# A change to a kernel

A Trainium2 kernel in raw Bass. Each change is traced through the code before it is run; then its result is given, and at the end why.

## The inputs

The reference program's inputs, by name, type and shape:

~~~text
x: float32 [8, 256, 256]
ctx_1024: float32 [8, 120, 256]
L0_xattn_Wq: float32 [256, 512]
L0_xattn_Wkv: float32 [256, 1024]
L0_xattn_null_kv: float32 [2, 64]
L0_xattn_ln_q_g: float32 [512]
L0_xattn_ln_q_b: float32 [512]
L0_xattn_ln_out_g: float32 [512]
L0_xattn_ln_out_b: float32 [512]
L0_xattn_Wout: float32 [512, 256]
L0_ffn_norm_weight: float32 [256]
L0_ffn_router_w: float32 [8, 256]
L0_ffn_router_b: float32 [8]
L0_ffn_fc1_w: float32 [8, 1024, 256]
L0_ffn_fc1_b: float32 [8, 1024]
L0_ffn_fc2_w: float32 [8, 256, 1024]
L0_ffn_fc2_b: float32 [8, 256]
~~~

## The kernel

This version passes the check below. Parts that the changes do not touch are left out, as marked.

~~~python
from contextlib import ExitStack
import concourse.bass as bass
from concourse import mybir
ALU = mybir.AluOpType
ACT = mybir.ActivationFunctionType
AX = mybir.AxisListType
F32 = mybir.dt.float32
F32R = mybir.dt.float32r
BF16 = mybir.dt.bfloat16
I32 = mybir.dt.int32
U32 = mybir.dt.uint32
P = 128
EPS = 1e-5
TOP_BIT = 30
FAR = 999.0
def steps(eng, n, stages, between=None):
    lag = max(l for l, _ in stages)
    head = lag + 2
    pairs = (n - max(0, *(-l for l, _ in stages)) - head) // 2
    def step(i):
        for l, stage in stages:
            if 0 <= i - l < n:
                stage(i - l, (i - l) % 2, (i - l) // 2)
    for i in range(head):
        step(i)
    if between:
        between()
    if pairs > 1:
        with eng.Fori(0, pairs) as j:
            for h in range(2):
                for l, stage in stages:
                    first = head + h - l
                    stage(2 * j + first, first % 2, j + first // 2)
    else:
        pairs = 0
    for i in range(head + 2 * pairs, n + lag):
        step(i)
def at_least(eng, sem, value):
    if isinstance(value, int) and value <= 0:
        return
    eng.wait_ge(sem, value)
def wait_apart(eng, sem, value, passes):
    at_least(eng, sem, value)
    if not isinstance(value, int):
        eng.sem_inc(passes)
def xattn_experts(nc, a, out, xn_dram):
    NB, NX, H = 8, 256, 256
    M = a["ctxT"].shape[-1]
    M1 = M + 1
    INNER = a["wq"].shape[-1]
    HEADS, HD = 8, INNER // 8
    C = INNER // P
    KH = H // P
    T = NB * NX
    NT = T // P
    E = a["w1T"].shape[0]
    FF = a["w1T"].shape[-1]
    FC = FF // P
    CAP = T // E
    CS = CAP // P
    ET = E * NT
    assert ET == P and CS == 2
    ctx = ExitStack()
    with ctx:
        def sb(name, shape, dt=F32):
            return ctx.enter_context(nc.sbuf_tensor(name, shape, dt))
        attention = ExitStack()
        def sba(name, shape, dt=F32):
            return attention.enter_context(nc.sbuf_tensor(name, shape, dt))
        def pb(name):
            return ctx.enter_context(nc.psum_tensor(name, [P, 512], F32))
        def sem(name):
            return ctx.enter_context(nc.semaphore(name))
        def sem2(name):
            return [sem(name + "_even"), sem(name + "_odd")]
        const = sb("const", [P, 5, P])
        ident, upper, group, before, ones = (const[:, i, :] for i in range(5))
        constb = sb("constb", [P, 4, P], BF16)
        identb, upperb, groupb, beforeb = (constb[:, i, :] for i in range(4))
        slots = sb("slots", [P, CAP])
        slotsb = sb("slotsb", [P, CAP], BF16)
        tokid = sb("tokid", [P, ET, 2])
        go = sb("go", [P, C])
        bo = sb("bo", [P, C])
        bout = sb("bout", [P, H])
        nw = sb("nw", [P, KH])
        rw = sb("rw", [P, KH, E])
        rb = sb("rb", [P, E])
        b1 = sb("b1", [P, E, FC])
        b2 = sb("b2", [P, E, H])
        nullk = sb("nullk", [P, C])
        nnullk = sb("nnullk", [P, C])
        mhalf = sb("mhalf", [P, 2])
        stat1 = sb("stat1", [P, 2, 6])
        mv1 = sb("mv1", [P, 2, 2])
        var1 = sb("var1", [P, 2, 1])
        r1 = sb("r1", [P, 2, 1])
        nm1 = sb("nm1", [P, 2, 1])
        x1 = sb("x1", [P, 2, H])
        xn = sb("xn", [P, 2, H])
        logit = sb("logit", [P, E, NT])
        lmax = sb("lmax", [P, NT])
        lsum = sb("lsum", [P, NT])
        lrec = sb("lrec", [P, NT])
        prob = sb("prob", [P, E, NT])
        probT = sb("probT", [P, P])
        hits = sb("hits", [P, 3, P], BF16)
        count = sb("count", [P, 3])
        passed = sb("passed", [P, 3])
        digit = sb("digit", [P, 1])
        digiti = sb("digiti", [P, 1], I32)
        weight = sb("weight", [P, 3])
        trial = sb("trial", [P, 2, 4], I32)
        more = sb("more", [P, TOP_BIT // 2, 4], I32)
        mask = sb("mask", [P, 2, P], BF16)
        maskT = sb("maskT", [P, 2, P], BF16)
        rows = sb("rows", [P, 2])
        rowsb = sb("rowsb", [P, 2, P], BF16)
        slotg = sb("slotg", [P, P])
        slote = sb("slote", [P, P])
        slot = sb("slot", [P, P])
        gate = sb("gate", [P, E, NT])
        gsum = sb("gsum", [P, NT])
        grec = sb("grec", [P, NT])
        gres = sb("gres", [P, ET])
        list5 = sb("list5", [P, ET, 5], BF16)
        ghm = sb("ghm", [P, 2, CS])
        ge = sb("ge", [P, 2, CS])
        listed = sb("listed", [P, 2, CS, 5])
        idx = sb("idx", [P, 2, CS], I32)
        w1 = sb("w1", [P, KH, FF])
        w2 = sb("w2", [P, FC, H])
        w1_hi = sb("w1_hi", [P, 2, KH, FF], F32R)
        w1_lo = sb("w1_lo", [P, 2, KH, FF], F32R)
        w2_hi = sb("w2_hi", [P, 2, FC, H], F32R)
        w2_lo = sb("w2_lo", [P, 2, FC, H], F32R)
        wk = sba("wk", [P, KH, INNER])
        wv = sba("wv", [P, KH, INNER])
        wq = sba("wq", [P, KH, INNER])
        wo = sba("wo", [P, C, H])
        bow = sba("bow", [P, C, P])
        gq = sba("gq", [P, INNER])
        bq = sba("bq", [P, INNER])
        wqsum = sba("wqsum", [P, KH])
        wqmean = sba("wqmean", [P, KH])
        cT = sba("cT", [P, 2, KH, M])
        nkmax0 = sba("nkmax0", [P, 2, C])
        nkmax = sba("nkmax", [P, 2, C])
        nulld = sba("nulld", [P, 2, C])
        kexp = sba("kexp", [P, 2, C, M1])
        ksum = sba("ksum", [P, 2, C])
        krec = sba("krec", [P, 2, C])
        keT = sba("keT", [M1, INNER])
        vs = sba("vs", [M1, 2, INNER])
        kv = sba("kv", [P, NB, C, P])
        xT = sba("xT", [P, 2, KH, P])
        xs = sba("xs", [P, 2, H])
        xr = sba("xr", [P, 2, H])
        statx = sba("statx", [P, 2, 6])
        squares = sba("squares", [P, 2, INNER], BF16)
        sumsq = sba("sumsq", [P, 2, 1])
        stato = sba("stato", [P, 2, 6])
        mvx = sba("mvx", [P, 2, 2])
        mvo = sba("mvo", [P, 2, 2])
        epsx = sba("epsx", [P, 2, 1])
        varq = sba("varq", [P, 2, 1])
        varo = sba("varo", [P, 2, 1])
        rq = sba("rq", [P, 2, 1])
        ro = sba("ro", [P, 2, 1])
        zq = sba("zq", [P, 2, INNER])
        nqmax = sba("nqmax", [P, 2, HEADS])
        qsum = sba("qsum", [P, 2, HEADS])
        qrec = sba("qrec", [P, 2, HEADS])
        qT = sba("qT", [P, INNER])
        os_ = sba("os", [P, 2, INNER])
        oT = sba("oT", [P, INNER])
        xnT = sba("xnT", [P, H])
        attention.close()
        onehot = sb("onehot", [P, NT, CAP], BF16)
        xe = sb("xe", [P, 2, CS, H])
        xeT_hi = sb("xeT_hi", [P, KH, CAP], F32R)
        xeT_lo = sb("xeT_lo", [P, KH, CAP], F32R)
        hm = sb("hm", [P, FC, CAP])
        hm_hi = sb("hm_hi", [P, FC, CAP], F32R)
        hm_lo = sb("hm_lo", [P, FC, CAP], F32R)
        yb = sb("yb", [P, 2, CS, H])
        ys = sb("ys", [P, 2, CS, H])
        bank = [pb(f"bank{i}") for i in range(8)]
        s_in = sem("s_in")
# ... lines 190 to 243 left out
        s_rank = sem("s_rank")
        s_sel = sem("s_sel")
        s_oh = sem("s_oh")
        s_il = sem("s_il")
        s_idx = sem("s_idx")
# ... lines 249 to 251 left out
        s_w1 = sem("s_w1")
        s_w2 = sem("s_w2")
        s_w1h = sem("s_w1h")
        s_w2h = sem("s_w2h")
        s_w1l = sem("s_w1l")
        s_w2l = sem("s_w2l")
# ... lines 258 to 260 left out
        s_hml = sem("s_hml")
        s_y = sem("s_y")
        s_yb = sem("s_yb")
        s_ys = sem("s_ys")
        s_sc = sem2("s_sc")
        s_pass_dve, s_pass_pool, s_pass_sp = sem("s_pass_dve"), sem("s_pass_pool"), sem("s_pass_sp")
        G = FC // 2
        def quarter(w, p, j):
            w = w[:] if p is None else w[:, p]
            rows, cols = w.shape[1], w.shape[2]
            if rows == KH:
                return w[:, j // 2, (j % 2) * (cols // 2):(j % 2 + 1) * (cols // 2)]
            return w[:, 2 * j:2 * j + 2, :]
        def bcast(ap, n):
            return ap.rearrange("(a n) -> a n", a=1).to_broadcast([P, n])
        PREP_BIAS = 1 + C
        PREP_GAIN = PREP_BIAS + 3 * KH + 1 + C
        PREP_DONE = PREP_GAIN + 1 + C + KH
        CONSTS = 8
        SM_PROB = 5
        ROUNDS = TOP_BIT // 2
        masks = bank[4][:, :].bitcast(BF16)
        SEL_RANKS, SEL_DONE = 2, 14
        def bit_counted(k):
            return 2 + 6 * k + 3
        BIT_MASKS = bit_counted(ROUNDS - 1) + 5
        early = ((wk[:], a["wk"]), (nullk[:], a["nullk"]), (wv[:], a["wv"]), (const[:], a["const"]))
# ... lines 288 to 294 left out
        def _(sp):
            def ctx_load(b, p, r):
                wait_apart(sp, s_v, b - 1, s_pass_sp)
                sp.dma_start(cT[:, p], a["ctxT"][b]).then_inc(s_ctx[p], 16)
            def w_load(e, p, r):
                wait_apart(sp, s_w1l, 4 * e, s_pass_sp)
                sp.dma_start(w1[:], a["w1T"][e]).then_inc(s_w1, 16)
                wait_apart(sp, s_w2l, 4 * e, s_pass_sp)
                sp.dma_start(w2[:], a["w2T"][e]).then_inc(s_w2, 16)
            def x_load(t, p, r):
                wait_apart(sp, s_eps, 3 * (t - 1), s_pass_sp)
                wait_apart(sp, s_q, t - 1, s_pass_sp)
                sp.dma_start(xT[:, p], a["xT"][r][:, :, p * P:(p + 1) * P]).then_inc(s_x[p], 16)
                sp.dma_start(xs[:, p], a["x"][r][p * P:(p + 1) * P, :]).then_inc(s_x[p], 16)
            ctx_load(0, 0, 0)
            for dst, src in early:
                sp.dma_start(dst, src).then_inc(s_in, 16)
            for p in range(2):
                sp.dma_start(vs[M:M1, p, :], a["nullv"]).then_inc(s_null, 16)
            ctx_load(1, 1, 0)
            for dst, src in middle:
                sp.dma_start(dst, src).then_inc(s_mid, 16)
            for t in range(2):
                x_load(t, t, 0)
            for dst, src in late:
                sp.dma_start(dst, src).then_inc(s_late, 16)
            w_load(0, 0, 0)
            steps(sp, NB - 2, [(0, lambda b, p, r: ctx_load(b + 2, p, r + 1))])
            def xr_load(t, p, r):
                wait_apart(sp, s_x1, t - 1, s_pass_sp)
                sp.dma_start(xr[:, p], a["x"][r][p * P:(p + 1) * P, :]).then_inc(s_xr[p], 16)
            def x_store(t, p, r):
                sp.wait_ge(s_x1, t + 1)
                sp.dma_start(out[r][p * P:(p + 1) * P, :], x1[:, p]).then_inc(s_xst[p], 16)
                sp.wait_ge(s_xn, t + 1)
                sp.dma_start(xn_dram[r][p * P:(p + 1) * P, :], xn[:, p]).then_inc(s_xst[p], 16)
            steps(sp, NT, [(0, lambda t, p, r: None if isinstance(t, int) and t < 2 else x_load(t, p, r)),
                           (3, xr_load), (6, x_store)])
            steps(sp, E - 1, [(0, lambda e, p, r: w_load(e + 1, 1 - p, r + p))])
        @block.tensor
        def _(pe):
            K, V, TK, CKV = bank[0], bank[1], bank[2], bank[3]
            mean_q, mean_o, bias_o = bank[4], bank[5], bank[6]
            def k_and_v(b, p, r):
                pe.wait_ge(s_ctx[p], 16 * (r + 1))
                at_least(pe, s_kexp, b)
                for c in range(C):
                    for k in range(KH):
                        mm = pe.matmul(K[:, c * M:(c + 1) * M], wk[:, k, c * P:(c + 1) * P], cT[:, p, k, :],
                                       start=(k == 0), stop=(k == KH - 1))
                mm.then_inc(s_k, 1)
                at_least(pe, s_vs, b)
                for k in range(KH):
                    mm = pe.matmul(V[0:M, :], cT[:, p, k, :], wv[:, k, :], start=(k == 0), stop=(k == KH - 1))
                mm.then_inc(s_v, 1)
            def k_turn(b, p, r):
                pe.wait_ge(s_kexp, b + 1)
                at_least(pe, s_keTs, b)
                for c in range(C):
                    mm = pe.transpose(TK[0:M1, c * P:(c + 1) * P], kexp[:, p, c, :], ident)
                mm.then_inc(s_keT, 1)
            def k_times_v(b, p, r):
                pe.wait_ge(s_keTs, b + 1)
                pe.wait_ge(s_vs, b + 1)
                at_least(pe, s_kv, b)
                for c in range(C):
                    mm = pe.matmul(CKV[:, c * P:(c + 1) * P], keT[:, c * P:(c + 1) * P],
                                   vs[:, p, c * P:(c + 1) * P], start=True, stop=True)
                mm.then_inc(s_ctxkv, 1)
# ... lines 364 to 379 left out
            Q, O = bank[0:2], bank[2:4]
            TQ, TO, W, X = bank[4:8]
            def queries(t, p, r):
                pe.wait_ge(s_x[p], 32 * (r + 1))
                at_least(pe, s_u, t - 1)
                for k in range(KH):
                    mm = pe.matmul(Q[p][:, :], xT[:, p, k, :], wq[:, k, :], start=(k == 0), stop=(k == KH - 1))
                mm.then_inc(s_q, 1)
            def q_turn(t, p, r):
                pe.wait_ge(s_qe, t + 1)
                at_least(pe, s_qTs, t)
                for c in range(C):
                    mm = pe.transpose(TQ[:, c * P:(c + 1) * P], zq[:, p, c * P:(c + 1) * P], ident)
                mm.then_inc(s_qT, 1)
            def attend(t, p, r):
                pe.wait_ge(s_qTs, t + 1)
                if isinstance(t, int) and t < 2:
                    pe.wait_ge(s_kv, NB)
                at_least(pe, s_os, t - 1)
                for c in range(C):
                    mm = pe.matmul(O[p][:, c * P:(c + 1) * P], qT[:, c * P:(c + 1) * P], kv[:, r, c, :],
                                   start=True, stop=True)
                mm.then_inc(s_o, 1)
            def o_turn(t, p, r):
                pe.wait_ge(s_os, t + 1)
                at_least(pe, s_oTs, t)
                for c in range(C):
                    mm = pe.transpose(TO[:, c * P:(c + 1) * P], os_[:, p, c * P:(c + 1) * P], ident)
                mm.then_inc(s_oT, 1)
            def project(t, p, r):
                pe.wait_ge(s_oTs, t + 1)
                at_least(pe, s_x1, t)
                for c in range(C):
                    mm = pe.matmul(W[:, 0:H], oT[:, c * P:(c + 1) * P], wo[:, c, :],
                                   start=(c == 0), stop=(c == C - 1))
                mm.then_inc(s_w, 1)
            def xn_turn(t, p, r):
                pe.wait_ge(s_xn, t + 1)
                at_least(pe, s_logit, t)
                for k in range(KH):
                    mm = pe.transpose(X[:, k * P:(k + 1) * P], xn[:, p, k * P:(k + 1) * P], ident)
                mm.then_inc(s_xnT, 1)
            def route(t, p, r):
                pe.wait_ge(s_xnTs, t + 1)
                for k in range(KH):
                    mm = pe.matmul(X[:, H:H + E], xnT[:, k * P:(k + 1) * P], rw[:, k, :],
                                   start=(k == 0), stop=(k == KH - 1))
                mm.then_inc(s_lg, 1)
            pe.wait_ge(s_kexp, NB)
            pe.wait_ge(s_vs, NB)
            pe.wait_ge(s_prep, PREP_DONE)
            steps(pe, NT, [(5, xn_turn), (2, q_turn), (3, o_turn), (0, queries), (2, attend), (3, project),
                           (5, route)])
            SEL = bank[0]
            pe.wait_ge(s_sm, SM_PROB)
            pe.transpose(SEL[:, 0:P], prob[:].rearrange("p e t -> p (e t)"), ident).then_inc(s_pT, 1)
            for k in range(ROUNDS):
                pe.wait_ge(s_bit, bit_counted(k))
                pe.matmul(bank[1][:, 0:3], group, count[:], start=True, stop=True).then_inc(s_cnt, 1)
            pe.wait_ge(s_bit, BIT_MASKS)
            for m in range(2):
                mm = pe.transpose(masks[:, m * P:(m + 1) * P], mask[:, m, :], identb)
            mm.then_inc(s_mT, 1)
            pe.wait_ge(s_sel, SEL_RANKS)
            pe.matmul(bank[2][:, 0:P], upperb, maskT[:, 0, :], start=True, stop=False)
            pe.matmul(bank[2][:, 0:P], rowsb[:, 0, :], beforeb, start=False, stop=True).then_inc(s_rank, 1)
            pe.matmul(bank[3][:, 0:P], upperb, maskT[:, 1, :], start=True, stop=False)
            pe.matmul(bank[3][:, 0:P], rowsb[:, 1, :], beforeb, start=False, stop=False)
            pe.matmul(bank[3][:, 0:P], rowsb[:, 0, :], groupb, start=False, stop=True).then_inc(s_rank, 1)
            LIST, XE = bank[0], bank[1]
            HB, Y = bank[2:6], bank[6:8]
            def lists(e, p, r):
                pe.wait_ge(s_oh, e + 1)
                at_least(pe, s_idx, 4 * e)
                for s in range(CS):
                    for t in range(NT):
                        mm = pe.matmul(LIST[:, 5 * s:5 * s + 5], onehot[:, t, s * P:(s + 1) * P],
                                       list5[:, e * NT + t, :],
                                       start=(t == 0), stop=(t == NT - 1))
                mm.then_inc(s_il, 1)
            def xe_turn(e, p, r):
                pe.wait_ge(s_xe[p], 32 * (r + 1))
                at_least(pe, s_xes, 2 * KH * e)
                for s in range(CS):
                    for k in range(KH):
                        mm = pe.transpose(XE[:, k * CAP + s * P:k * CAP + (s + 1) * P],
                                          xe[:, p, s, k * P:(k + 1) * P], ident)
                mm.then_inc(s_xeT, 1)
            def first(e, p, r):
                pe.wait_ge(s_xes, 2 * KH * (e + 1))
                pe.wait_ge(s_w1l, 4 * (e + 1))
                for g in range(G):
                    at_least(pe, s_hm, G * e + g - 3)
                    for f in range(2 * g, 2 * g + 2):
                        into = HB[g % 4][:, (f % 2) * CAP:(f % 2 + 1) * CAP]
                        col = slice(f * P, (f + 1) * P)
                        for k in range(KH):
                            pe.matmul(into, w1_hi[:, p, k, col], xeT_lo[:, k, :], start=(k == 0), stop=False)
                            pe.matmul(into, w1_hi[:, p, k, col], xeT_hi[:, k, :], start=False, stop=False)
                            mm = pe.matmul(into, w1_lo[:, p, k, col], xeT_hi[:, k, :], start=False,
                                           stop=(k == KH - 1))
                    mm.then_inc(s_h, 1)
            def second(s, e, p):
                at_least(pe, s_yb, CS * e + s - 1)
                for f in range(FC):
                    if s == 0 and f == 0:
                        pe.wait_ge(s_w2l, 4 * (e + 1))
                    if s == 0 and f % 2 == 0:
                        pe.wait_ge(s_hml, G * e + f // 2 + 1)
                    col = slice(s * P, (s + 1) * P)
                    pe.matmul(Y[s][:, 0:H], hm_hi[:, f, col], w2_lo[:, p, f, :], start=(f == 0), stop=False)
                    pe.matmul(Y[s][:, 0:H], hm_hi[:, f, col], w2_hi[:, p, f, :], start=False, stop=False)
                    mm = pe.matmul(Y[s][:, 0:H], hm_lo[:, f, col], w2_hi[:, p, f, :], start=False,
                                   stop=(f == FC - 1))
                mm.then_inc(s_y, 1)
            pe.wait_ge(s_sel, SEL_DONE)
            steps(pe, E, [(0, lists), (1, first), (1, lambda e, p, r: second(0, e, p)), (0, xe_turn),
                          (1, lambda e, p, r: second(1, e, p))])
        @block.vector
        def _(dve):
            K, CKV = bank[0], bank[3]
            mean_q, mean_o, bias_o = bank[4], bank[5], bank[6]
            dve.wait_ge(s_in, 16 * len(early))
            dve.tensor_scalar(nnullk[:], nullk[:], -1.0, None, ALU.mult).then_inc(s_prep, 1)
            dve.wait_ge(s_prep, 1)
            def weights():
                dve.wait_ge(s_mid, 16 * len(middle))
                for c in range(C):
                    dve.tensor_scalar(bow[:, c, :], ones, bo[:, c:c + 1], float(H), ALU.mult, ALU.mult)\
                       .then_inc(s_prep, 1)
# ... lines 510 to 517 left out
                dve.wait_ge(s_prep, PREP_BIAS + 2 * KH)
                dve.tensor_scalar(wqmean[:], wqsum[:], 1.0 / INNER, None, ALU.mult).then_inc(s_prep, 1)
                dve.wait_ge(s_prep, PREP_BIAS + 2 * KH + 1)
                for k in range(KH):
                    dve.tensor_scalar(wq[:, k, :], wq[:, k, :], wqmean[:, k:k + 1], None, ALU.subtract)\
                       .then_inc(s_prep, 1)
                dve.wait_ge(s_mean, 2)
                for c in range(C):
                    dve.tensor_scalar(wo[:, c, :], wo[:, c, :], go[:, c:c + 1], None, ALU.mult)\
                       .then_inc(s_prep, 1)
                dve.tensor_copy(bout[:], bias_o[:, 0:H]).then_inc(s_prep, 1)
                for k in range(KH):
                    dve.tensor_scalar(rw[:, k, :], rw[:, k, :], nw[:, k:k + 1], None, ALU.mult)\
                       .then_inc(s_prep, 1)
                dve.wait_ge(s_mean, 3)
# ... lines 533 to 536 left out
            def k_max(b, p, r):
                dve.wait_ge(s_k, b + 1)
                at_least(dve, s_kexp, b - 1)
                dve.tensor_reduce(nkmax0[:, p, :], K[:, 0:C * M].rearrange("q (c m) -> q c m", c=C), AX.X,
                                  ALU.max, negate=True).then_inc(s_kneg, 1)
                dve.wait_ge(s_kneg, 3 * b + 1)
                dve.tensor_tensor(nkmax[:, p, :], nkmax0[:, p, :], nnullk[:], ALU.min).then_inc(s_kneg, 1)
                dve.wait_ge(s_kneg, 3 * b + 2)
                dve.tensor_tensor(nulld[:, p, :], nkmax[:, p, :], nullk[:], ALU.add).then_inc(s_kneg, 1)
            def kv_scale(b, p, r):
                if isinstance(b, int) and b == 0:
                    dve.wait_ge(s_const, CONSTS)
                dve.wait_ge(s_kexp, b + 1)
# ... lines 550 to 563 left out
            Q, O = bank[0:2], bank[2:4]
            W, X = bank[6:8]
            heads = "q (h d) -> q h d"
            def x_stats(t, p, r):
                dve.wait_ge(s_x[p], 32 * (r + 1))
                dve.bn_stats(statx[:, p, :], xs[:, p, :]).then_inc(s_eps, 1)
                wait_apart(dve, s_eps, 3 * t + 1, s_pass_dve)
                dve.bn_aggr(mvx[:, p, :], statx[:, p, :]).then_inc(s_eps, 1)
                dve.wait_ge(s_eps, 3 * t + 2)
                dve.tensor_scalar(epsx[:, p, :], mvx[:, p, 1:2], EPS, EPS, ALU.add, ALU.mult).then_inc(s_eps, 1)
            def q_var(t, p, r):
                dve.wait_ge(s_sq, t + 1)
                dve.wait_ge(s_eps, 3 * t + 3)
                at_least(dve, s_rq, t - 1)
                dve.scalar_tensor_tensor(out=varq[:, p, :], in0=sumsq[:, p, :], scalar=1.0 / INNER,
                                         in1=epsx[:, p, :], op0=ALU.mult, op1=ALU.add).then_inc(s_var, 1)
            def q_norm(t, p, r):
                dve.wait_ge(s_rq, t + 1)
                at_least(dve, s_qT, t - 1)
                dve.scalar_tensor_tensor(out=zq[:, p, :], in0=Q[p][:, :], scalar=rq[:, p, :], in1=gq[:],
                                         op0=ALU.mult, op1=ALU.mult).then_inc(s_u, 1)
            def q_max(t, p, r):
                dve.wait_ge(s_zb, t + 1)
                at_least(dve, s_qe, t - 1)
                dve.tensor_reduce(nqmax[:, p, :], zq[:, p, :].rearrange(heads, d=HD), AX.X, ALU.max, negate=True)\
                   .then_inc(s_qmax, 1)
            def q_rec(t, p, r):
                dve.wait_ge(s_qe, t + 1)
                dve.reciprocal(qrec[:, p, :], qsum[:, p, :]).then_inc(s_qrec, 1)
            def o_scale(t, p, r):
# ... lines 594 to 604 left out
                dve.wait_ge(s_ostat, 3 * t + 2)
                dve.tensor_scalar(varo[:, p, :], mvo[:, p, 1:2], EPS, None, ALU.add).then_inc(s_ostat, 1)
            def residual(t, p, r):
                dve.wait_ge(s_w, t + 1)
# ... lines 609 to 622 left out
            def take_logits(t, p, r):
                dve.wait_ge(s_lg, t + 1)
                dve.tensor_tensor(logit[:, :, t], X[:, H:H + E],
                                  rb[:], ALU.add).then_inc(s_logit, 1)
            dve.wait_ge(s_late, 16 * len(late))
            dve.wait_ge(s_prep, PREP_DONE)
            steps(dve, NT, [(1, q_norm), (4, residual), (1, q_max), (0, x_stats), (0, q_var), (2, q_rec),
                            (2, o_scale), (5, take_logits)])
            by_tile = "q e t -> q t e"
            dve.wait_ge(s_logit, NT)
            dve.tensor_reduce(lmax[:], logit[:].rearrange(by_tile), AX.X, ALU.max).then_inc(s_sm, 1)
            dve.wait_ge(s_sm, 1)
            dve.tensor_tensor(logit[:], logit[:], lmax[:].unsqueeze(1).to_broadcast([P, E, NT]), ALU.subtract)\
               .then_inc(s_sm, 1)
            dve.wait_ge(s_lexp, 1)
# ... lines 638 to 640 left out
            dve.wait_ge(s_sm, 4)
            dve.tensor_tensor(prob[:], prob[:], lrec[:].unsqueeze(1).to_broadcast([P, E, NT]), ALU.mult)\
               .then_inc(s_sm, 1)
            dve.wait_ge(s_pT, 1)
            dve.tensor_copy(probT[:], bank[0][:, 0:P]).then_inc(s_bit, 1)
            dve.tensor_copy(trial[:, 0, :], more[:, 0, :]).then_inc(s_bit, 1)
            for k in range(ROUNDS):
# ... lines 648 to 654 left out
                                  accum_out=digit[:]).then_inc(s_bit, 1)
                dve.wait_ge(s_bit, bit_counted(k) + 1)
                dve.tensor_scalar(digiti[:], digit[:], float(1 << (TOP_BIT - 2 - 2 * k)), None, ALU.mult)\
                   .then_inc(s_bit, 1)
                dve.wait_ge(s_bit, bit_counted(k) + 2)
                step_bits = more[:, min(k + 1, TOP_BIT // 2 - 1), :]
                dve.scalar_tensor_tensor(out=nxt, in0=step_bits, scalar=digiti[:], in1=now[:, 0:1].to_broadcast([P, 4]),
                                         op0=ALU.bitwise_or, op1=ALU.bitwise_or).then_inc(s_bit, 1)
            threshold = trial[:, (TOP_BIT // 2) % 2, 0:1].bitcast(F32)
            dve.wait_ge(s_bit, bit_counted(ROUNDS - 1) + 3)
            dve.tensor_scalar(mask[:, 0, :], probT[:], threshold, 0.0, ALU.is_gt, ALU.add,
                              accum_out=rows[:, 0:1]).then_inc(s_bit, 1)
            dve.tensor_scalar(mask[:, 1, :], probT[:], threshold, 0.0, ALU.is_equal, ALU.add,
                              accum_out=rows[:, 1:2]).then_inc(s_bit, 1)
            dve.wait_ge(s_bit, BIT_MASKS)
            dve.tensor_copy(rowsb[:], rows[:].unsqueeze(2).to_broadcast([P, 2, P])).then_inc(s_sel, 1)
            dve.wait_ge(s_mT, 1)
            dve.tensor_copy(maskT[:], masks[:, 0:2 * P].rearrange("q (m n) -> q m n", m=2)).then_inc(s_sel, 1)
            dve.wait_ge(s_sel, 2)
            dve.wait_ge(s_rank, 2)
            dve.scalar_tensor_tensor(out=slotg[:], in0=bank[2][:, 0:P], scalar=-FAR, in1=maskT[:, 0, :],
                                     op0=ALU.add, op1=ALU.mult).then_inc(s_sel, 1)
            dve.scalar_tensor_tensor(out=slote[:], in0=bank[3][:, 0:P], scalar=-FAR, in1=maskT[:, 1, :],
                                     op0=ALU.add, op1=ALU.mult).then_inc(s_sel, 1)
            dve.wait_ge(s_sel, 4)
            dve.scalar_tensor_tensor(out=slot[:], in0=slotg[:], scalar=FAR, in1=slote[:],
                                     op0=ALU.add, op1=ALU.add).then_inc(s_sel, 1)
            dve.wait_ge(s_sel, 5)
            flat = gate[:].rearrange("q e t -> q (e t)")
            dve.scalar_tensor_tensor(out=flat, in0=slot[:], scalar=CAP - 0.5,
                                     in1=prob[:].rearrange("q e t -> q (e t)"),
                                     op0=ALU.is_lt, op1=ALU.mult).then_inc(s_sel, 1)
            dve.wait_ge(s_sel, 6)
            dve.tensor_reduce(gsum[:], gate[:].rearrange(by_tile), AX.X, ALU.add).then_inc(s_sel, 1)
            dve.wait_ge(s_sel, 7)
            dve.tensor_scalar(gsum[:], gsum[:], 1e-9, None, ALU.max).then_inc(s_sel, 1)
            dve.wait_ge(s_sel, 8)
            dve.reciprocal(grec[:], gsum[:]).then_inc(s_sel, 1)
            dve.wait_ge(s_sel, 9)
            dve.tensor_tensor(gate[:], gate[:], grec[:].unsqueeze(1).to_broadcast([P, E, NT]), ALU.mult)\
               .then_inc(s_sel, 1)
            dve.wait_ge(s_sel, 10)
            dve.tensor_copy(list5[:, :, 2], flat).then_inc(s_sel, 1)
            dve.wait_ge(s_sel, 11)
            dve.tensor_tensor(gres[:], flat, list5[:, :, 2], ALU.subtract).then_inc(s_sel, 1)
            dve.wait_ge(s_sel, 12)
            dve.tensor_copy(list5[:, :, 3], gres[:]).then_inc(s_sel, 1)
            dve.wait_ge(s_sel, 13)
            dve.tensor_tensor(list5[:, :, 4], gres[:], list5[:, :, 3], ALU.subtract).then_inc(s_sel, 1)
            LIST, XE, Y = bank[0], bank[1], bank[6:8]
            def one_hots(e, tiles):
                at_least(dve, s_il, e)
                for t in tiles:
                    ins = dve.tensor_scalar(onehot[:, t, :], slotsb[:], slot[:, bass.ds(e * NT + t, 1)], None,
                                            ALU.is_equal)
                if t == NT - 1:
                    ins.then_inc(s_oh, 1)
            def take_lists(e, p, r):
                dve.wait_ge(s_il, e + 1)
                at_least(dve, s_sc[p], 32 * r)
                dve.tensor_copy(listed[:, p, :, :], LIST[:, 0:5 * CS].rearrange("q (s f) -> q s f", f=5))\
                   .then_inc(s_idx, 1)
                dve.wait_ge(s_idx, 4 * e + 1)
                dve.tensor_tensor(idx[:, p, :], listed[:, p, :, 0], listed[:, p, :, 1], ALU.add).then_inc(s_idx, 1)
                dve.tensor_tensor(ghm[:, p, :], listed[:, p, :, 2], listed[:, p, :, 3], ALU.add).then_inc(s_idx, 1)
                dve.wait_ge(s_idx, 4 * e + 3)
                dve.tensor_tensor(ge[:, p, :], ghm[:, p, :], listed[:, p, :, 4], ALU.add).then_inc(s_idx, 1)
            def split_xe(e, p, r):
                dve.wait_ge(s_xeT, e + 1)
                at_least(dve, s_h, G * e)
                for k in range(KH):
                    dve.tensor_scalar(xeT_hi[:, k, :], XE[:, k * CAP:(k + 1) * CAP], nw[:, k:k + 1], None,
                                      ALU.mult).then_inc(s_xes, 1)
                for k in range(KH):
                    dve.wait_ge(s_xes, 2 * KH * e + k + 1)
                    dve.scalar_tensor_tensor(out=xeT_lo[:, k, :], in0=XE[:, k * CAP:(k + 1) * CAP],
                                             scalar=nw[:, k:k + 1], in1=xeT_hi[:, k, :].bitcast(F32),
                                             op0=ALU.mult, op1=ALU.subtract).then_inc(s_xes, 1)
            def split_hm(e, g):
                dve.wait_ge(s_hmh, G * e + g + 1)
                dve.tensor_tensor(hm_lo[:, 2 * g:2 * g + 2, :], hm[:, 2 * g:2 * g + 2, :],
                                  hm_hi[:, 2 * g:2 * g + 2, :].bitcast(F32), ALU.subtract).then_inc(s_hml, 1)
            def w1_low(e, p, r):
                if isinstance(e, int) and e < 2:
                    return
                for j in range(4):
                    dve.wait_ge(s_w1h, 4 * e + j + 1)
                    dve.tensor_tensor(quarter(w1_lo, p, j), quarter(w1, None, j),
                                      quarter(w1_hi, p, j).bitcast(F32), ALU.subtract).then_inc(s_w1l, 1)
            def add_bias(s, e, p):
                dve.wait_ge(s_y, CS * e + s + 1)
                if s == 0:
                    at_least(dve, s_ys, CS * (e - 1))
                dve.tensor_tensor(yb[:, p, s, :], Y[s][:, 0:H], b2[:, e, :], ALU.add).then_inc(s_yb, 1)
            stages = [(0, take_lists)]
            for g in range(G):
                stages += [(1, lambda e, p, r, g=g: split_hm(e, g)),
                           (-1, lambda e, p, r, g=g: one_hots(e, range(2 * g, 2 * g + 2)))]
            stages += [(1, lambda e, p, r: add_bias(0, e, p)), (-1, lambda e, p, r: one_hots(e, range(2 * G, 3 * G))),
                       (0, split_xe), (-1, lambda e, p, r: one_hots(e, range(3 * G, NT))),
                       (1, lambda e, p, r: add_bias(1, e, p)), (-1, w1_low)]
            one_hots(0, range(NT))
            steps(dve, E, stages)
        @block.scalar
        def _(act):
            K, V, TK = bank[0], bank[1], bank[2]
            def k_exp(b, p, r):
                act.wait_ge(s_kneg, 3 * (b + 1))
                at_least(act, s_keT, b - 1)
                at_least(act, s_ksum, 2 * (b - 1))
                for c in range(C):
                    act.activation(kexp[:, p, c, 0:M], K[:, c * M:(c + 1) * M], ACT.Exp,
                                   bias=nkmax[:, p, c:c + 1], accum_out=ksum[:, p, c:c + 1])
                act.activation(kexp[:, p, :, M], nulld[:, p, :], ACT.Exp).then_inc(s_kexp, 1)
            def v_copy(b, p, r):
                act.wait_ge(s_v, b + 1)
                at_least(act, s_ctxkv, b - 1)
                act.activation(vs[0:M, p, :], V[0:M, :], ACT.Copy).then_inc(s_vs, 1)
            def keT_copy(b, p, r):
                act.wait_ge(s_keT, b + 1)
                at_least(act, s_ctxkv, b)
                act.activation(keT[:], TK[0:M1, :], ACT.Copy).then_inc(s_keTs, 1)
            act.wait_ge(s_null, 32)
            steps(act, NB, [(1, keT_copy), (0, k_exp), (0, v_copy)])
            Q = bank[0:2]
            TQ, TO, W, X = bank[4:8]
            def q_squares(t, p, r):
                act.wait_ge(s_q, t + 1)
                at_least(act, s_var, t - 1)
                act.activation(squares[:, p, :], Q[p][:, :], ACT.Square, accum_out=sumsq[:, p, :]).then_inc(s_sq, 1)
            def q_exp(t, p, r):
                act.wait_ge(s_qmax, t + 1)
                at_least(act, s_qrec, t - 1)
                for h in range(HEADS):
                    part = zq[:, p, h * HD:(h + 1) * HD]
                    ins = act.activation(part, part, ACT.Exp, bias=nqmax[:, p, h:h + 1],
                                         accum_out=qsum[:, p, h:h + 1])
                ins.then_inc(s_qe, 1)
            def qT_copy(t, p, r):
                act.wait_ge(s_qT, t + 1)
                at_least(act, s_o, t)
                act.activation(qT[:], TQ[:, :], ACT.Copy).then_inc(s_qTs, 1)
            def oT_copy(t, p, r):
                act.wait_ge(s_oT, t + 1)
                at_least(act, s_w, t)
                act.activation(oT[:], TO[:, :], ACT.Copy).then_inc(s_oTs, 1)
            def xn_scale(t, p, r):
                act.wait_ge(s_r1, 2 * (t + 1))
                act.wait_ge(s_x1, t + 1)
                at_least(act, s_xnT, t - 1)
                at_least(act, s_xst[p], 32 * r)
                act.activation(xn[:, p, :], x1[:, p, :], ACT.Identity, bias=nm1[:, p, :], scale=r1[:, p, :]).then_inc(s_xn, 1)
            def xnT_copy(t, p, r):
                act.wait_ge(s_xnT, t + 1)
                at_least(act, s_lg, t)
                act.activation(xnT[:], X[:, 0:H], ACT.Copy).then_inc(s_xnTs, 1)
            steps(act, NT, [(5, xnT_copy), (2, qT_copy), (3, oT_copy), (4, xn_scale), (0, q_squares),
                            (1, q_exp)])
            act.wait_ge(s_sm, 2)
            act.activation(prob[:], logit[:], ACT.Exp).then_inc(s_lexp, 1)
            def w1_high(e, p, r):
                for j in range(4):
                    if j == 0:
                        act.wait_ge(s_w1, 16 * (e + 1))
                        at_least(act, s_h, G * (e - 1))
                    act.activation(quarter(w1_hi, p, j), quarter(w1, None, j), ACT.Copy).then_inc(s_w1h, 1)
            def w2_high(e, p, j):
                if j == 0:
                    act.wait_ge(s_w2, 16 * (e + 1))
                    at_least(act, s_y, CS * (e - 1))
                act.activation(quarter(w2_hi, p, j), quarter(w2, None, j), ACT.Copy).then_inc(s_w2h, 1)
            for e in range(2):
                w1_high(e, e, 0)
                for j in range(4):
                    w2_high(e, e, j)
            HB = bank[2:6]
            def gelu(e, g):
                act.wait_ge(s_h, G * e + g + 1)
                at_least(act, s_hml, G * (e - 1) + g + 1)
                for f in range(2 * g, 2 * g + 2):
                    ins = act.activation(hm[:, f, :], HB[g % 4][:, (f % 2) * CAP:(f % 2 + 1) * CAP], ACT.Gelu,
                                         bias=b1[:, bass.ds(e, 1), f])
                ins.then_inc(s_hm, 1)
            def hm_high(e, g):
                act.wait_ge(s_hm, G * e + g + 1)
                if g == 0:
                    at_least(act, s_y, CS * e)
                act.activation(hm_hi[:, 2 * g:2 * g + 2, :], hm[:, 2 * g:2 * g + 2, :], ACT.Copy)\
                   .then_inc(s_hmh, 1)
            def weigh(e, p, r):
                for s in range(CS):
                    act.wait_ge(s_yb, CS * e + s + 1)
                    if s == 0:
                        at_least(act, s_sc[p], 32 * r)
                    act.activation(ys[:, p, s, :], yb[:, p, s, :], ACT.Copy, scale=ge[:, p, s:s + 1])\
                       .then_inc(s_ys, 1)
            stages = []
            for g in range(G):
                stages += [(1, lambda e, p, r, g=g: gelu(e, g)),
                           (0, lambda e, p, r, g=g: None if isinstance(e, int) and e < 2 else w2_high(e, p, g)),
                           (1, lambda e, p, r, g=g: hm_high(e, g))]
            stages += [(-1, lambda e, p, r: None if isinstance(e, int) and e < 2 else w1_high(e, p, r)), (1, weigh)]
            steps(act, E, stages)
        @block.gpsimd
        def _(pool):
            pool.memset(mhalf[:], -0.5).then_inc(s_const, 1)
            pool.memset(kv[:], 0.0).then_inc(s_const, 1)
            pool.wait_ge(s_in, 16 * len(early))
            for i in range(4):
                pool.tensor_copy(constb[:, i, :], const[:, i, :]).then_inc(s_const, 1)
            pool.wait_ge(s_mid, 16 * len(middle))
            pool.tensor_copy(slotsb[:], slots[:]).then_inc(s_const, 1)
            pool.tensor_copy(list5[:, :, 0:2], tokid[:]).then_inc(s_const, 1)
            def q_root(t, p, r):
                pool.wait_ge(s_var, t + 1)
                at_least(pool, s_u, t - 1)
                pool.tensor_tensor(rq[:, p, :], varq[:, p, :], mhalf[:, 0:1], ALU.pow).then_inc(s_rq, 1)
            def q_bias(t, p, r):
                pool.wait_ge(s_u, t + 1)
                pool.tensor_tensor(zq[:, p, :], zq[:, p, :], bq[:], ALU.add).then_inc(s_zb, 1)
            def o_root(t, p, r):
                pool.wait_ge(s_ostat, 3 * (t + 1))
                at_least(pool, s_x1, t - 1)
                pool.tensor_tensor(ro[:, p, :], varo[:, p, :], mhalf[:, 0:1], ALU.pow).then_inc(s_ro, 1)
            def x_bias(t, p, r):
                pool.wait_ge(s_xr[p], 16 * (r + 1))
                pool.tensor_tensor(xr[:, p, :], xr[:, p, :], bout[:], ALU.add).then_inc(s_xb, 1)
            def x1_root(t, p, r):
                pool.wait_ge(s_x1stat, 3 * (t + 1))
                at_least(pool, s_xn, t - 1)
                pool.tensor_tensor(r1[:, p, :], var1[:, p, :], mhalf[:, 0:1], ALU.pow).then_inc(s_r1, 1)
                wait_apart(pool, s_r1, 2 * t + 1, s_pass_pool)
                pool.tensor_scalar(nm1[:, p, :], mv1[:, p, 0:1], r1[:, p, :], -1.0, ALU.mult, ALU.mult)\
                    .then_inc(s_r1, 1)
            pool.wait_ge(s_late, 16 * len(late))
            pool.wait_ge(s_const, CONSTS)
            pool.wait_ge(s_prep, PREP_DONE)
            steps(pool, NT, [(1, q_bias), (4, x1_root), (3, x_bias), (0, q_root), (2, o_root)])
            xn_rows = xn_dram.rearrange("b n h -> (b n) h")
            out_rows = out.rearrange("b n h -> (b n) h")
            def gather(e, p, r):
                at_least(pool, s_xeT, e - 1)
                wait_apart(pool, s_idx, 4 * (e + 1), s_pass_pool)
                for s in range(CS):
                    pool.indirect_dma_start(
                        xe[:, p, s, :], None, xn_rows,
                        bass.IndirectOffsetOnAxis(ap=idx[:, p, s:s + 1].bitcast(U32), axis=0)).then_inc(s_xe[p], 16)
            def scatter(e, p, r):
                if p == 0:
                    at_least(pool, s_sc[1], 32 * r)
                else:
                    pool.wait_ge(s_sc[0], 32 * (r + 1))
                wait_apart(pool, s_ys, CS * (e + 1), s_pass_pool)
                for s in range(CS):
                    pool.indirect_dma_start(
                        out_rows, bass.IndirectOffsetOnAxis(ap=idx[:, p, s:s + 1].bitcast(U32), axis=0),
                        ys[:, p, s, :], None, compute_op=ALU.add).then_inc(s_sc[p], 16)
            def w1_low(e, p, j):
                pool.wait_ge(s_w1h, 4 * e + j + 1)
                pool.tensor_tensor(quarter(w1_lo, p, j), quarter(w1, None, j), quarter(w1_hi, p, j).bitcast(F32),
                                   ALU.subtract).then_inc(s_w1l, 1)
            def w2_low(e, p, r):
                for j in range(4):
                    pool.wait_ge(s_w2h, 4 * e + j + 1)
                    pool.tensor_tensor(quarter(w2_lo, p, j), quarter(w2, None, j),
                                       quarter(w2_hi, p, j).bitcast(F32), ALU.subtract).then_inc(s_w2l, 1)
            for e in range(2):
                for j in range(4):
                    w1_low(e, e, j)
                w2_low(e, e, 0)
            for p in range(2):
                pool.wait_ge(s_xst[p], 32 * (NT // 2))
            steps(pool, E, [(2, scatter), (0, gather),
                            (0, lambda e, p, r: None if isinstance(e, int) and e < 2 else w2_low(e, p, r))])
            for p in range(2):
                pool.wait_ge(s_sc[p], 32 * (E // 2))
def build(nc, args, out):
    xn_dram = nc.dram_tensor("xn_rows", (8, 256, 256), F32, kind="Internal").ap()
    xattn_experts(nc, args, out, xn_dram)
def kernel(**inputs):
# ... lines 935 to 940 left out
    tile_of, expert_of = part % 16, part // 16
    same = expert_of[:, None] == expert_of[None, :]
    const = _np.stack([_np.eye(128), part[:, None] < part[None, :], same,
                       same & (tile_of[:, None] < tile_of[None, :]), _np.full((128, 128), 1 / 256)], 1)
    tokid = _np.stack([_np.broadcast_to(part[:, None], (128, 128)),
                       _np.broadcast_to(128 * tile_of[None, :], (128, 128))], 2)
    more = _np.array([[j << (28 - 2 * k) for j in range(4)] for k in range(15)], _np.int32).reshape(-1)
    wkv = i["L0_xattn_Wkv"]
    def rows(w):
        return w.reshape(-1, 128, w.shape[-1]).transpose(1, 0, 2)
    named = {
        "x": i["x"],
# ... lines 953 to 957 left out
        "nullk": _np.tile(i["L0_xattn_null_kv"][0], 2)[:, None].repeat(4, 1),
        "nullv": _np.tile(i["L0_xattn_null_kv"][1], 8)[None, :],
# ... lines 960 to 978 left out
    for name, value in named.items():
        value = _np.ascontiguousarray(value)
        arrays[f"in_{name}_dram"] = value
        args[name] = nc.dram_tensor(f"in_{name}_dram", value.shape, _mybir.dt.from_np(value.dtype),
                                    kind="ExternalInput").ap()
    out = nc.dram_tensor("out_0_dram", (8, 256, 256), F32, kind="ExternalOutput").ap()
    build(nc, args, out)
    r = _run(nc, [arrays], core_ids=[0])
    return r.results[0]["out_0_dram"]
~~~

## The check

Each version is built for the chip and then run in the instruction-level simulator with its race detector on. The run must end, and the outputs must be finite and agree with the reference within bounds. A version can fail by a data race, a semaphore race, a deadlock, NaN or inf, wrong values, a read of memory that it has not written, or a refusal by the build. The simulator fills memory that was never written with NaN and refuses most reads of bytes that still belong to an earlier tile.

## Change 1, to the kernel above

~~~diff
--- before.py
+++ after.py
@@ -126,6 +126,7 @@
         list5 = sb("list5", [P, ET, 5], BF16)
         ghm = sb("ghm", [P, 2, CS])
         ge = sb("ge", [P, 2, CS])
+        fields = sb("fields", [P, NT, 5], BF16)
         listed = sb("listed", [P, 2, CS, 5])
         idx = sb("idx", [P, 2, CS], I32)
         w1 = sb("w1", [P, KH, FF])
@@ -449,12 +450,12 @@
             LIST, XE = bank[0], bank[1]
             HB, Y = bank[2:6], bank[6:8]
             def lists(e, p, r):
-                pe.wait_ge(s_oh, e + 1)
+                pe.wait_ge(s_oh, 2 * (e + 1))
                 at_least(pe, s_idx, 4 * e)
                 for s in range(CS):
                     for t in range(NT):
                         mm = pe.matmul(LIST[:, 5 * s:5 * s + 5], onehot[:, t, s * P:(s + 1) * P],
-                                       list5[:, e * NT + t, :],
+                                       fields[:, t, :],
                                        start=(t == 0), stop=(t == NT - 1))
                 mm.then_inc(s_il, 1)
             def xe_turn(e, p, r):
@@ -704,6 +705,8 @@
             LIST, XE, Y = bank[0], bank[1], bank[6:8]
             def one_hots(e, tiles):
                 at_least(dve, s_il, e)
+                if 0 in tiles:
+                    dve.tensor_copy(fields[:], list5[:, bass.ds(e * NT, NT), :]).then_inc(s_oh, 1)
                 for t in tiles:
                     ins = dve.tensor_scalar(onehot[:, t, :], slotsb[:], slot[:, bass.ds(e * NT + t, 1)], None,
                                             ALU.is_equal)
@@ -818,15 +821,15 @@
                         act.wait_ge(s_w1, 16 * (e + 1))
                         at_least(act, s_h, G * (e - 1))
                     act.activation(quarter(w1_hi, p, j), quarter(w1, None, j), ACT.Copy).then_inc(s_w1h, 1)
-            def w2_high(e, p, j):
-                if j == 0:
-                    act.wait_ge(s_w2, 16 * (e + 1))
-                    at_least(act, s_y, CS * (e - 1))
-                act.activation(quarter(w2_hi, p, j), quarter(w2, None, j), ACT.Copy).then_inc(s_w2h, 1)
+            def w2_high(e, p, r):
+                for j in range(4):
+                    if j == 0:
+                        act.wait_ge(s_w2, 16 * (e + 1))
+                        at_least(act, s_y, CS * (e - 1))
+                    act.activation(quarter(w2_hi, p, j), quarter(w2, None, j), ACT.Copy).then_inc(s_w2h, 1)
             for e in range(2):
                 w1_high(e, e, 0)
-                for j in range(4):
-                    w2_high(e, e, j)
+                w2_high(e, e, 0)
             HB = bank[2:6]
             def gelu(e, g):
                 act.wait_ge(s_h, G * e + g + 1)
@@ -848,12 +851,12 @@
                         at_least(act, s_sc[p], 32 * r)
                     act.activation(ys[:, p, s, :], yb[:, p, s, :], ACT.Copy, scale=ge[:, p, s:s + 1])\
                        .then_inc(s_ys, 1)
-            stages = []
-            for g in range(G):
-                stages += [(1, lambda e, p, r, g=g: gelu(e, g)),
-                           (0, lambda e, p, r, g=g: None if isinstance(e, int) and e < 2 else w2_high(e, p, g)),
-                           (1, lambda e, p, r, g=g: hm_high(e, g))]
-            stages += [(-1, lambda e, p, r: None if isinstance(e, int) and e < 2 else w1_high(e, p, r)), (1, weigh)]
+            def later(split):
+                return lambda e, p, r: None if isinstance(e, int) and e < 2 else split(e, p, r)
+            stages = [(1, lambda e, p, r: gelu(e, 0))]
+            for g in range(1, G):
+                stages += [(1, lambda e, p, r, g=g: gelu(e, g)), (1, lambda e, p, r, g=g: hm_high(e, g - 1))]
+            stages += [(1, lambda e, p, r: hm_high(e, G - 1)), (0, later(w2_high)), (-1, later(w1_high)), (1, weigh)]
             steps(act, E, stages)
         @block.gpsimd
         def _(pool):
~~~

### Trace

1. The hunks, in order.
   - Hunk 1 adds one buffer, `fields` [P, NT, 5] BF16, with a single slot.
   - Hunk 2 makes PE's `lists` wait for `s_oh` 2 * (e + 1) instead of e + 1, and takes its moving operand from `fields[:, t, :]` instead of `list5[:, e * NT + t, :]`.
   - Hunk 3 adds a DVE `tensor_copy` from `list5` to `fields` in `one_hots`, when tile 0 is in the range, with an increment of `s_oh`.
   - Hunk 4 puts the loop over j inside ACT's `w2_high` and adapts the prologue (`w2`, `w2_hi`, `s_w2h`).
   - Hunk 5 reorders ACT's expert stages: `gelu`, `hm_high`, `w2_high`, `w1_high`, `weigh`.

2. Shapes and space. NT = 8 * 256 / 128 = 16, so `fields` takes 16 * 5 * 2 = 160 bytes per partition, a small growth. E = 128 / 16 = 8. `bass.ds(e * NT, NT)` covers rows 0..15 for e = 0 and 112..127 for e = 7, inside the 128 rows of `list5`. Both sides of the copy are [P, 16, 5] BF16 in SBUF, legal for DVE. In the matmul, `onehot` and `fields` are both BF16 and the moving operand is [P, 5], as before.

3. Does `s_oh` count right? `quarter` splits `w2` into four pairs of rows, which makes FC = 8 and G = 4. The ranges of a later expert are 0–1, 2–3, 4–5, 6–7, 8–11 and 12–15. Only the first contains 0, and only the last ends with `t == NT - 1`. The prologue `one_hots(0, range(NT))` meets both conditions. Each expert therefore adds two: after e = 0 the count is 2, after e = 3 it is 8, after e = 7 it is 16, and PE waits for 2, 8 and 16. Could the copy for e + 1 supply a missing count? It sits behind `at_least(dve, s_il, e)`, taken with e + 1, which `lists(e)` raises only after PE has passed its own wait. The count closes, with both increments coming from DVE.

4. Can the single `fields` be overwritten while PE reads it? The copy for expert 1 waits for `s_il` 1, attached to the last matmul of `lists(0)`. The Trainium skill's TensorE page states that matmuls start and end in program order, so the increment covers all 32 matmuls. For e = 4 the wait is 4 and for e = 7 it is 7. The write after the read is ordered on every trip. The read after the write is held by the second increment for the expert and the first one together, since the total must reach 2 * (e + 1).

5. Who writes the source, `list5`, before the copy reads it? Columns 0 and 1 come from Pool: `pool.tensor_copy(list5[:, :, 0:2], tokid[:]).then_inc(s_const, 1)`. DVE has taken `dve.wait_ge(s_const, CONSTS)` in `kv_scale` for b = 0, and there are 1 + 1 + 4 + 1 + 1 = 8 increments. That part is ordered. Part of `kv_scale` is left out, but this line is printed.

6. Column 2 is written with the increment of `s_sel` to 11, and DVE then takes `dve.wait_ge(s_sel, 11)`. Column 3 is written with the increment to 14 or 13? The increments: slotg and slote bring 4, slot 5, gate 6, gsum 7 and 8, grec 9, gate 10, column 2 gives 11, gres 12, column 3 gives 13, column 4 gives 14. `dve.wait_ge(s_sel, 13)` therefore covers column 3.

7. Column 4 is left: `dve.tensor_tensor(list5[:, :, 4], gres[:], list5[:, :, 3], ALU.subtract).then_inc(s_sel, 1)`, which raises `s_sel` to 14. After it come only bank aliases, function definitions and the `stages` list, and then `one_hots(0, range(NT))`. In it, `at_least(dve, s_il, 0)` returns at once, because the value is an int not above 0. The next DVE instruction is the new `tensor_copy(fields[:], list5[:, bass.ds(0, NT), :])`, which reads column 4 of rows 0..15. No DVE wait for `s_sel` 14 lies between them.

8. Is queue order on DVE enough? The Trainium skill's VectorE page says the drain after an instruction does not make a same-engine read after write safe: a `tensor_copy` of a just-written tile was measured to read stale data in the writer's last columns without a semaphore. Rows 0..15 are the head of the written range, so the stale tail might miss them on the chip. That is no ordering, however: nothing makes the write complete before the read starts, and the two accesses share bytes.

9. Did the old code have this pair? There the first reader of `list5` column 4 was PE, behind `pe.wait_ge(s_sel, SEL_DONE)` with SEL_DONE = 14. That wait still stands in PE, but now it guards a reader of `fields`, not the DVE copy. The old prologue's `tensor_scalar` read `slotsb` and `slot`; `slot` completed under `dve.wait_ge(s_sel, 5)`, and `slotsb` under `s_const`. The old neighbours were ordered; the new copy is the one that is not. For e = 1 and later, `s_il` at 1 follows PE's `SEL_DONE` wait, so those copies are ordered. The fault is the first copy alone.

10. ACT's order: can it block? Step i runs `gelu(i-1, 0)`, then pairs up to `hm_high(i-1, 3)`, then `w2_high(i)`, `w1_high(i+1)`, `weigh(i-1)`. `gelu(e, g)` needs `s_h` 4e + g + 1. PE's `first` needs `s_hm` 4e + g - 3, which earlier gelus supply, never a `hm_high`. `hm_high(e, 0)` needs `s_y` 2e, the second matmuls of e - 1. At step 3, `w2_high(2)` was already issued in step 2 and needs `s_w2` 48 and `s_y` 2. `second(0, 2)` runs on PE at step 3 and needs `s_w2l` 12, from Pool after `w2_high(2)`. No cycle appears. The last step, i = 8, has only lag-1 stages.

11. Buffer reuse on ACT: `w2_high(e)` still waits for `s_y` 2(e - 1) before writing slot p, which the matmuls of e - 2 read. `hm_high` keeps its `s_hm` wait, and `gelu` keeps `s_hml` 4(e - 1) + g + 1 before rewriting `hm`. The first two trips skip the ints below 2 through `later`, as the prologue has done them. These places hold.

12. Weighing. The ACT reorder, the counts of `s_oh` and the reuse of `fields` close. The write of `list5[:, :, 4]` and the first copy into `fields` are back to back on DVE with no wait between, on every schedule, and a race detector should report them before the expert loop begins. The forecast is a data race.

Verdict before the run: it fails with a data race (chance of passing: 5 in 100).

### Result

The version failed with a data race.

~~~text
RaceCondition: Single-core race (core 0)
READ(list5) without proper synchronization with prior op WRITE(list5) which is DVE instruction #448, but this READ is only synchronized with DVE instructions through #447.
Prior Instruction I-2845 : DVE TensorTensor wait:S[s_sel]>=13 out=[dt.bfloat16@list5_set+4:[[640, 128], [5, 128]]] in=[dt.float32@gres_set:[[128, 128], [1, 128]], dt.bfloat16@list5_set+3:[[640, 128], [5, 128]]] op=AluOpType.subtract  update:S[s_sel]++1
Current Instruction I-2846 : DVE TensorCopy out=[dt.bfloat16@fields_set:[[80, 128], [1, 80]]] in=[dt.bfloat16@list5_set:[[640, 128], [1, 80]]]  update:S[s_oh]++1
~~~

## Trying a fix

Step 7 found this fault. Instruction #448 (I-2845) is the write of `list5[:, :, 4]` after `s_sel` 13; I-2846 is the first copy into `fields`, synchronized only through #447. The repair must make DVE wait for `s_sel` 14, `SEL_DONE`, before `one_hots(0, range(NT))`.

~~~diff
--- before.py
+++ after.py
@@ -757,4 +757,5 @@
                        (0, split_xe), (-1, lambda e, p, r: one_hots(e, range(3 * G, NT))),
                        (1, lambda e, p, r: add_bias(1, e, p)), (-1, w1_low)]
+            dve.wait_ge(s_sel, SEL_DONE)
             one_hots(0, range(NT))
             steps(dve, E, stages)
~~~

Fourteen increments of `s_sel` all come from DVE instructions before the new wait, so it can complete and the column 4 write has landed before the copy starts. Later copies follow the same wait. No count or space changes. The remaining risk is a fault hidden behind the first one: the reordered expert stages on ACT, the doubled `s_oh` counts or the reuse of `fields`; the recount of their waits finds each closed. Chance of passing: 93 in 100.

The patched version passed the check.

The run confirms that this wait was the only order missing for the check; the patched version was not run on a chip. The patch cures the fault and keeps the whole change. The sixteen prologue one-hot writes, which read only `slotsb` and `slot`, now also come after the wait, though they do not need it. The ACT reorder and the doubled `s_oh` counts passed only together, so neither is proven alone.

## Why change 1 failed

The rule comes from the message and from the Trainium skill's VectorE page: queue order and the drain do not make a same-engine read after write safe. In the passing kernel, column 4 was first read by PE, behind `pe.wait_ge(s_sel, SEL_DONE)`. The page measured stale data in a writer's tail. Here the copy reads the first 16 of 128 elements, so whether a chip would return stale bytes is not run and unclear.

The trace in hindsight. The trace reached the real cause. Steps 7 and 8 decided it, and step 9 correctly names PE's `SEL_DONE` wait as the old protection. Recounted: `s_sel` 14, `CONSTS` 8, 32 matmuls, `s_oh` 2 to 16, 160 bytes. The patched version differs from the failing one only by the added wait, so it also settles, for the simulator, what steps 4, 10 and 11 concluded of the single `fields` buffer and the reordered ACT stages. Step 5 rests on a printed line of the partly left-out `kv_scale`, whose call is left out as well.

To carry over. When a read moves from one engine to another, check that the new reader is ordered after the last write, by a wait of its own, by an explicit drain where the writer is on the same engine, or through a chain of waits, as the later copies are through `s_il`. On DVE, being next in the queue after the writer is not such an order, and a helper's first trip may skip the wait that gives it.
